# A change to a kernel

A Trainium2 kernel in raw Bass for eight cores. Each change is traced through the code before it is run; then its result is given, and at the end why.

## The inputs

From the reference program:

~~~python
kernel_name = 'mk_conv_seq_d2_conv_nchw64_778ff8'
_drawn_inputs = setup_inputs
def setup_inputs(seed: int = 0):
    np.random.seed(seed)
    _w = jnp.asarray
    def _rec_inputs():
        import jax
        import jax.numpy as jnp
        _gk = jax.random.key(seed)
        x = -0.0009438 + 1 * jax.random.normal(jax.random.fold_in(_gk, 1), (2, 64, 96, 96), jnp.float32)
        return x
    x = _rec_inputs()
    def _L0_conv_setup():
        import jax, jax.numpy as jnp
        import numpy as np
        B, C, IC, H, W = (2, 64, 32, 96, 96)
        key = jax.random.key(seed)
        ks = jax.random.split(key, 8)
        s_in = 1.0 / np.sqrt(C)
        s_ic = 1.0 / np.sqrt(IC)
        return {'x': jax.random.normal(ks[0], (B, C, H, W), dtype=jnp.float32), 'Wg': jax.random.uniform(ks[1], (IC, C), jnp.float32, -s_in, s_in), 'bg': jax.random.uniform(ks[2], (IC,), jnp.float32, -s_in, s_in), 'Wt': jax.random.uniform(ks[3], (IC, C), jnp.float32, -s_in, s_in), 'bt': jax.random.uniform(ks[4], (IC,), jnp.float32, -s_in, s_in), 'Wp': jax.random.uniform(ks[5], (IC, C), jnp.float32, -s_in, s_in), 'bp': jax.random.uniform(ks[6], (IC,), jnp.float32, -s_in, s_in), 'Wo': jax.random.uniform(ks[7], (C, IC), jnp.float32, -s_ic, s_ic), 'bo': jax.random.uniform(jax.random.fold_in(key, 9), (C,), jnp.float32, -s_ic, s_ic)}
    _L0_conv_all = _L0_conv_setup()
    _L0_conv_in = {k: v for k, v in _L0_conv_all.items() if k in ('Wg', 'bg', 'Wt', 'bt', 'Wp', 'bp', 'Wo', 'bo', )}
    del _L0_conv_all
    def _L1_conv_setup():
        import jax, jax.numpy as jnp
        import numpy as np
        key = jax.random.key(seed)
        ks = jax.random.split(key, 7)
        B, C, H, W = (4, 64, 64, 64)
        C8 = C // 8
        return {'x': jax.random.normal(ks[0], (B, C, H, W), dtype=jnp.float32), 'Wq': jax.random.normal(ks[1], (C8, C), dtype=jnp.float32) * 0.05, 'bq': jax.random.normal(ks[2], (C8,), dtype=jnp.float32) * 0.05, 'Wk': jax.random.normal(ks[3], (C8, C), dtype=jnp.float32) * 0.05, 'bk': jax.random.normal(ks[4], (C8,), dtype=jnp.float32) * 0.05, 'Wv': jax.random.normal(ks[5], (C, C), dtype=jnp.float32) * 0.05, 'bv': jax.random.normal(ks[6], (C,), dtype=jnp.float32) * 0.05}
    _L1_conv_all = _L1_conv_setup()
    _L1_conv_in = {k: v for k, v in _L1_conv_all.items() if k in ('Wq', 'bq', 'Wk', 'bk', 'Wv', 'bv', )}
    del _L1_conv_all
    return {
        "x": x,
        "L0_conv_Wg": _L0_conv_in["Wg"],
        "L0_conv_bg": _L0_conv_in["bg"],
        "L0_conv_Wt": _L0_conv_in["Wt"],
        "L0_conv_bt": _L0_conv_in["bt"],
        "L0_conv_Wp": _L0_conv_in["Wp"],
        "L0_conv_bp": _L0_conv_in["bp"],
        "L0_conv_Wo": _L0_conv_in["Wo"],
        "L0_conv_bo": _L0_conv_in["bo"],
        "L1_conv_Wq": _L1_conv_in["Wq"],
        "L1_conv_bq": _L1_conv_in["bq"],
        "L1_conv_Wk": _L1_conv_in["Wk"],
        "L1_conv_bk": _L1_conv_in["bk"],
        "L1_conv_Wv": _L1_conv_in["Wv"],
        "L1_conv_bv": _L1_conv_in["bv"],
    }
def setup_inputs(seed=0):
    import zlib
    import numpy as np
    out = dict(_drawn_inputs(seed))
    spreads = {}
    factors = {'L0_conv_bt': 4.802, 'L0_conv_bp': 8.0, 'L1_conv_bq': 8.0, 'L1_conv_bk': 8.0}
    for name, (base, spread) in spreads.items():
        noise = np.random.default_rng([zlib.crc32(name.encode()), seed]).standard_normal(out[name].shape)
        drawn = base * np.exp(spread * noise) if base else spread * noise
        out[name] = jnp.asarray(drawn.astype(out[name].dtype))
    for name, factor in factors.items():
        out[name] = (out[name] * factor).astype(out[name].dtype)
    return out
~~~

## The kernel

This version passes the check below. Parts that the changes do not touch are left out, as marked.

~~~python
from contextlib import ExitStack
import concourse.bass as bass
from concourse import mybir
F32 = mybir.dt.float32
F32R = mybir.dt.float32r
ALU = mybir.AluOpType
ACT = mybir.ActivationFunctionType
AX = mybir.AxisListType
CORES = 8
C = 64
D = 32
DQ = 8
BANK = 512
K = 128
P3 = 3 * D
W_T, W_P, W_QK = 0, 2 * P3, 4 * P3
W_G = W_QK + 4 * D
W_V = W_G + 2 * D
W_O = W_V + 2 * C
W_BG = W_O + 4 * C
W_BV = W_BG + D
W_BT = W_BV + C
W_BP, W_BQK, W_BO = W_BT + 1, W_BT + 2, W_BT + 3
W_LOW, W_BLOW = W_BT + 4, W_BT + 5
W_COLS = W_BT + 6
def attention_kernel(nc, x, wpack, out):
    H = x.shape[1]
    N = 2 * H
    OWN = out.shape[1]
    T = N // 128
    TH = T // 2
    CH = H // BANK
    assert H % BANK == 0 and N % 128 == 0
    PARTS = CH
    PW = H // PARTS
    AU = -(-H // (2 * BANK))
    AW = [H // (4 * AU) * 2 + 2 * (u < H % (4 * AU) // 4) for u in range(AU)]
    A_AT = [2 * sum(AW[:u]) for u in range(AU)]
    A_UNITS = T * AU
    A_LEAD = 3
    assert 2 * sum(AW) == H and max(AW) <= BANK
    UW = 3 * BANK
    THIRDS = N // (2 * UW)
    QW = UW // 4
    QZ = BANK - QW
    ZE = 4
    P_SLOTS = 4
    TT = T // THIRDS
    B_UNITS = THIRDS * T * 2
    assert THIRDS * 2 * UW == N
    X1 = H // QW
    X_SETS = X1 // 4
    X_SET = H // X_SETS
    VT = 4
    V_JOBS = TH // VT
    CHANGE = [("qk", 0), ("qk", 1), ("qk", 2), ("v", 0), *[("x1", k) for k in range(4, 8)], ("qk", 3), ("v", 1),
              ("x1", 8), ("x1", 9), ("qk", 4), ("x1", 10), ("qk", 5), ("x1", 11), ("qk", 6), ("qk", 7), ("v", 2),
              ("qk", 8), ("qk", 9), ("scores", 0), ("qk", 10), ("qk", 11)]
    QK_BANKS = 3
    V_EARLY = sum(name == "v" for name, _ in CHANGE)
    V_AFTER = {j: V_EARLY + j - 1 for j in range(1, 1 + V_JOBS - V_EARLY)}
    assert X1 == 12 and V_JOBS % V_EARLY == 0
    BLOCKS = N // BANK
    OWN_BLOCKS = OWN // BANK
    EXTRA = OWN - OWN_BLOCKS * BANK
    assert OWN_BLOCKS == 2 and 0 < EXTRA <= 128
    first_a, first_b = list(range(3)), list(range(CH, CH + 3))
    others = [k for k in range(BLOCKS) if k not in first_a + first_b]
    others.sort(key=lambda k: k % CH // (CH // 3))
    CHUNKS = [first_a[:2], first_b[:2], [first_a[2], first_b[2]]] + [others[k:k + 2] for k in range(0, len(others), 2)]
    NJ = len(CHUNKS)
    OWN_CHUNKS = 3
    JW = 2 * BANK
    X_RING = 2
    P_EARLY, P_LATE = 2, 4
    P_RING = P_EARLY + P_LATE
    KEPT = 12
    PIECES = [(k, c) for k in range(OWN_BLOCKS) for c in range(2)]
    PW1 = BANK // 2
    BUFFERS = 3
    GT1 = 4
    GROUPS = [range(t, t + GT1) for t in range(0, T - GT1, GT1)] + [range(T - 4, T - 2), range(T - 2, T - 1), range(T - 1, T)]
    NG = len(GROUPS)
    GROUP_OF = {t: i for i, tiles in enumerate(GROUPS) for t in tiles}
    assert T % GT1 == 0 and KEPT % GT1 == 0
    FLUSHES = [range(t, t + 8) for t in range(0, T - 8, 8)] + [range(T - 8, T - 2), range(T - 2, T)]
    NF = len(FLUSHES)
    FLUSH_OF = {t: i for i, tiles in enumerate(FLUSHES) for t in tiles}
    FLUSH_AFTER = {(tiles.stop + 1, 7 if tiles.stop < T - 2 else 4): i for i, tiles in enumerate(FLUSHES[:-1])}
    FILL_AFTER = {}
    for t in range(T - 1):
        tiles = GROUPS[GROUP_OF[t]]
        late, n = t >= T - 8, t - tiles.start
        for piece in range(len(PIECES)):
            if n == 0:
                at = tiles.stop, 5 + piece
            elif late and len(tiles) == GT1:
                at = tiles.stop + (n + 1) // 2, (0, 0, 4, 0)[n] + piece
            else:
                at = tiles.stop + n, piece if late else 2 * piece
            assert at not in FILL_AFTER
            FILL_AFTER[at] = (t, piece)
    assert list(FILL_AFTER) == sorted(FILL_AFTER)
    SLOTS = []
    for t in range(T):
        for j in range(NJ):
            SLOTS.append(("scores", t, j))
            if (t, j) in FLUSH_AFTER:
                SLOTS.append(("flush", FLUSH_AFTER[t, j], 0))
    SLOTS.append(("flush", NF - 1, 0))
    ctx = ExitStack()
    with ctx:
        def sb(name, shape, dt=F32, stack=ctx):
            return stack.enter_context(nc.sbuf_tensor(name, shape, dt))
        def sem(name):
            return ctx.enter_context(nc.semaphore(name))
        w = sb("w", [128, W_COLS])
        w_half = sb("w_half", [128, 2, P3])
        ident = sb("ident", [128, 128])
        ones = sb("ones", [128, D])
        warm = sb("warm", [128, 128])
        warm_exp = sb("warm_exp", [128, 1])
        x_sb = sb("x_sb", [128, H])
        th = sb("th", [K, N], F32R)
        psd = sb("psd", [K, N], F32R)
        with ExitStack() as l0:
            ph = sb("ph", [K, N], F32R, l0)
            gT = sb("gT", [128, T * D], F32, l0)
            part = sb("part", [128, T, AU], F32, l0)
            negmax = sb("negmax", [128, T], F32, l0)
            nmh = sb("nmh", [128, T], F32R, l0)
            nml = sb("nml", [128, T], F32, l0)
            nmT = sb("nmT", [TT, THIRDS, 2, 128], F32R, l0)
            with ExitStack() as pass_a:
                absd = sb("absd", [128, AU, 2, BANK], F32, pass_a)
                raw = sb("raw", [P3, 2, BANK], F32, pass_a)
            with ExitStack() as pass_b:
                p0 = sb("p0", [128, P_SLOTS, UW], F32, pass_b)
                psum_p = sb("psum_p", [128, 2, 2, 4, QW], F32, pass_b)
                z_sb = sb("z_sb", [128, 2, QW], F32, pass_b)
                yn = sb("yn", [128, 2 * THIRDS, QW], F32, pass_b)
        with ExitStack() as l1:
            vT = sb("vT", [128, T * C], F32, l1)
            p1_early = sb("p1_early", [128, P_EARLY, 2, JW], F32, l1)
            p1_third = sb("p1_third", [128, X_RING, JW], F32, l1)
            p1_extra = sb("p1_extra", [128, KEPT, 2, EXTRA], F32, l1)
            vw = sb("vw", [128, KEPT, OWN_CHUNKS, C], F32, l1)
            negm = sb("negm", [128, 2, GT1, NJ], F32, l1)
            ssum = sb("ssum", [128, 2, GT1, NJ], F32, l1)
            factor = sb("factor", [128, 2, GT1, NJ], F32, l1)
            scaled = sb("scaled", [128, 2, GT1, NJ], F32, l1)
            least = sb("least", [128, 2, GT1], F32, l1)
            tile_sum = sb("tile_sum", [128, 2, GT1], F32, l1)
            inv = sb("inv", [128, 2, GT1], F32, l1)
            weight = sb("weight", [128, GT1, OWN_CHUNKS], F32, l1)
            with ExitStack() as change:
                qk_hi = sb("qk_hi", [128, QK_BANKS, QW], F32R, change)
# ... lines 158 to 160 left out
        ps = ctx.enter_context(nc.psum_tensor("ps", [128, 8, BANK], F32))
# ... lines 162 to 167 left out
        late_hi, late_lo, g_done = sem("late_hi"), sem("late_lo"), sem("g_done")
        nm_done, nm_hi, nm_lo, nm_t, nm_copied = (sem(n) for n in ("nm_done", "nm_hi", "nm_lo", "nm_t", "nm_copied"))
        nm_in = [sem(f"nm_in{k}") for k in range(THIRDS)]
        st_mm, p_exp, p_summed, p_used = sem("st_mm"), sem("p_exp"), sem("p_summed"), sem("p_used")
        y_copied, z_mm, z_copied, z_inv, y_done = (sem(n) for n in ("y_copied", "z_mm", "z_copied", "z_inv", "y_done"))
        wo_mm, x1_done = sem("wo_mm"), sem("x1_done")
# ... lines 174 to 183 left out
        def job_bank(k):
            return (k - len(jobs)) % 8
        GT = 3
        BLOCK_UNITS = BANK // 128 * AU
        AT_UNIT = {}
# ... lines 189 to 192 left out
        for k in range(THIRDS - 1):
            AT_UNIT[AU * TT * (k + 1) + 18] = ("maxima", k)
        free = [BLOCK_UNITS * k + 18 for k in range(BLOCKS) if BLOCK_UNITS * k + 18 not in AT_UNIT]
        for k in range(TH // GT):
            AT_UNIT[free[k]] = ("g", GT * k)
        A_ORDER = [("diff", 0)]
        issued, since = 1, BANK
        for g in range(A_UNITS):
            since = 0 if g in AT_UNIT else since + 1
            lead = min(A_LEAD - 1 if since < 3 else A_LEAD, 1 + g // 2)
            ahead = range(issued, min(g + lead + 1, A_UNITS))
            issued += len(ahead)
            A_ORDER += [("sum", g)] + ([AT_UNIT[g]] if since == 0 else []) + [("diff", k) for k in ahead]
        RING = [item for item in A_ORDER if item[0] != "sum"]
        LATE = [item for item in RING if item[0] in ("theta", "phi")]
        stacks = {"theta": (th, W_T, 1, W_BT), "phi": (ph, W_P, 2, W_BP)}
        def ring_banks(d):
            return ps[:, 4 * (d % 2) + 2:4 * (d % 2) + 4, :]
        def stack_weights(name, k):
            half = k // CH
            return w[:, stacks[name][1] + half * P3:stacks[name][1] + (half + 1) * P3]
        def block_of_x(k):
            return x_sb[:, k % CH * BANK:(k % CH + 1) * BANK]
        def split_target(name, c):
            if name in ("sum", "diff"):
                at = int(name == "diff") * H + c * BANK
                return psd[0:P3, at:at + BANK], 2, W_BP if name == "sum" else None
            dst, _, lo, bias = stacks[name]
            return dst[0:P3, c * BANK:(c + 1) * BANK], lo, bias
        def by_array(g):
            return g % (2 * T) // 2 % ZE == ZE - 1
        def unit(g):
            return ps[:, 3 * (g % 2):3 * (g % 2) + 3, :]
        def v_bank(k):
            return ps[:, 7 if k <= V_EARLY else 6 + (k - V_EARLY - 1) % 2, :]
        def buffer(r):
            return ps[:, 2 * (r % BUFFERS):2 * (r % BUFFERS) + 2, :]
        def count(r, kind):
            return sum(s[0] == kind for s in SLOTS[:r + 1])
        def place(t):
            return GROUP_OF[t] % 2, t - GROUPS[GROUP_OF[t]].start
        def p1(t):
            return p1_early[:, t % P_RING] if t % P_RING < P_EARLY else p1_late[:, t % P_RING - P_EARLY]
        block = ctx.enter_context(nc.Block())
        @block.sync
        def _(sp):
# ... lines 239 to 241 left out
            for third in range(THIRDS):
                if third < THIRDS - 1:
                    sp.wait_ge(d_read, RING.index(("maxima", third)) + 1)
                else:
                    sp.wait_ge(nm_copied, 1)
                for k in range(2):
                    sp.dma_start(th[P3 + k:P3 + k + 1, third * TT * 128:(third + 1) * TT * 128].bitcast(F32)
                                 .rearrange("a (t n) -> a t n", n=128),
                                 nmT[:, third, k, :].bitcast(F32)).then_inc(nm_in[third], 16)
            def move(dst, group, at, end):
                h = group % 2
                return sp.dma_start(dst[0:D, h * H + at:h * H + end].bitcast(F32),
                                    qk[D * group:D * group + D, at:end].bitcast(F32))
            sp.wait_ge(q_zero, 1)
            for k in range(X_SETS):
# ... lines 257 to 263 left out
            parts = [(k * BANK, (k + 1) * BANK, own_added, k + 1) for k in range(OWN_BLOCKS)]
            parts += [(OWN_BLOCKS * BANK, OWN, flush_added, NF)]
            for at, end, done, n in parts:
                sp.wait_ge(done, n)
                sp.dma_start(out[:, at:end], x_sb[:, at:end]).then_inc(result_out, 16)
            sp.wait_ge(result_out, 16 * len(parts))
        @block.tensor
        def _(pe):
# ... lines 272 to 275 left out
            pe.wait_ge(w_half_done, 4)
            for k, (name, c) in enumerate(jobs):
                if k >= 8:
                    pe.wait_ge(proj_lo, k - 7)
                if name == "sum":
                    pe.wait_ge(x_in[c], 16)
                lhs = w_half[:, int(name == "diff"), :] if name in ("sum", "diff") else stack_weights(name, c)
                nc.tensor.matmul(ps[0:P3, job_bank(k), :], lhs, block_of_x(c), start=True, stop=True).then_inc(proj_mm, 1)
            pe.wait_ge(rest_zero, 2)
            def half_unit(k, g, banks):
                t, u = divmod(g, AU)
                for c in range(2):
                    col = A_AT[u] + c * AW[u]
                    mm = nc.tensor.matmul(banks[:, c, 0:AW[u]], th[:, t * 128:(t + 1) * 128],
                                          psd[:, k * H + col:k * H + col + AW[u]], start=True, stop=True)
                return mm
            for n, (name, k) in enumerate(A_ORDER):
                if name == "sum":
                    if k >= 2:
                        pe.wait_ge(s_max, k - 1)
                    half_unit(0, k, ps[:, 4 * (k % 2):4 * (k % 2) + 2, :]).then_inc(s_mm, 1)
                    continue
                d = RING.index((name, k))
                if d >= 2:
                    pe.wait_ge(d_read, d - 1)
                banks = ring_banks(d)
                if name == "diff":
                    if k % BLOCK_UNITS == 0 and k >= 2 * BLOCK_UNITS:
                        pe.wait_ge(late_lo, LATE.index(("theta", k // BLOCK_UNITS)) + 1)
                    if k < 2:
                        pe.wait_ge(proj_lo, len(jobs) - (0 if k else 4))
                    mm = half_unit(1, k, banks)
                elif name == "maxima":
                    pe.wait_ge(ident_done, 1)
                    pe.wait_ge(nm_lo, k + 1)
                    nc.tensor.transpose(banks[0:TT, 0, 0:128], nmh[:, k * TT:(k + 1) * TT].bitcast(F32), ident[:, :])
                    mm = nc.tensor.transpose(banks[0:TT, 0, 128:256], nml[:, k * TT:(k + 1) * TT], ident[:, :])
                elif name == "g":
                    for t in range(GT):
                        mm = nc.tensor.matmul(banks[:, 0, t * 2 * D:(t + 1) * 2 * D],
                                              x_sb[:, (k + t) * 128:(k + t + 1) * 128], w[:, W_G:W_G + 2 * D],
                                              start=True, stop=True)
                else:
                    mm = nc.tensor.matmul(banks[0:P3, 0, :], stack_weights(name, k), block_of_x(k),
                                          start=True, stop=True)
                mm.then_inc(d_mm, 1)
            pe.wait_ge(s_max, A_UNITS)
            pe.wait_ge(d_read, len(RING))
            pe.wait_ge(late_lo, len(LATE))
            pe.wait_ge(ones_rows, 1)
            pe.wait_ge(ones_done, 1)
            pe.wait_ge(g_done, 1)
            def scores0(g):
                third, i = divmod(g, 2 * T)
                t, h = divmod(i, 2)
                if i == 0:
                    pe.wait_ge(nm_in[third], 32)
                for c in range(3):
                    at = (third * 2 + h) * UW + c * BANK
                    mm = nc.tensor.matmul(unit(g)[:, c, :], ph[:, t * 128:(t + 1) * 128], th[:, at:at + BANK],
                                          start=True, stop=True)
                mm.then_inc(st_mm, 1)
            def products0(g):
                i = g % (2 * T)
                t = i // 2
                for q in range(4):
                    mm = nc.tensor.matmul(ps[D * q:D * q + D, 6 + g % 2, 0:QW], gT[:, t * D:(t + 1) * D],
                                          p0[:, g % P_SLOTS, q * QW:(q + 1) * QW],
                                          start=(i < 2), stop=False, skip_group_check=True)
                if by_array(g):
                    for q in range(4):
                        mm = nc.tensor.matmul(ps[D * q:D * q + D, 6 + g % 2, QW:BANK], ones[:, :],
                                              p0[:, g % P_SLOTS, (q + 1) * QW - QZ:(q + 1) * QW],
                                              start=False, stop=False, skip_group_check=True)
                mm.then_inc(p_used, 1)
            def column_sums(third):
                pe.wait_ge(p_summed, (third + 1) * 2 * T)
                pe.wait_ge(y_copied, third + 1)
                for u in range(2):
                    for q in range(4):
                        nc.tensor.matmul(ps[D * q:D * q + D, 6 + u, QW:BANK], ones[:, :],
                                         psum_p[:, third % 2, u, q, QW - QZ:QW],
                                         start=False, stop=True, skip_group_check=True)
                for u in range(2):
                    for q in range(4):
                        mm = nc.tensor.matmul(ps[D * q:D * q + D, 6 + u, 0:QW - QZ], ones[:, :],
                                              psum_p[:, third % 2, u, q, 0:QW - QZ],
                                              start=True, stop=True, skip_group_check=True)
                mm.then_inc(z_mm, 1)
            def project_out(k):
                if k >= 4:
                    pe.wait_ge(x1_done, k - 3)
                pe.wait_ge(y_done, 2 * THIRDS - 2 + k // 4)
                for h in range(2):
                    mm = nc.tensor.matmul(ps[C * h:C * h + C, k % 4, 0:QW],
                                          w[:, W_O + C * (k % 4):W_O + C * (k % 4 + 1)],
                                          yn[:, THIRDS * h + k // 4, :], start=True, stop=True)
                mm.then_inc(wo_mm, 1)
            scores0(0)
            scores0(1)
            k = THIRDS - 1
            pe.wait_ge(nm_lo, k + 1)
            nc.tensor.transpose(ps[0:TT, 6, 0:128], nmh[:, k * TT:(k + 1) * TT].bitcast(F32), ident[:, :])
            nc.tensor.transpose(ps[0:TT, 6, 128:256], nml[:, k * TT:(k + 1) * TT], ident[:, :]).then_inc(nm_t, 1)
            for g in range(B_UNITS):
                third, i = divmod(g, 2 * T)
                pe.wait_ge(p_exp, g + 1)
                if g + 2 < B_UNITS:
                    scores0(g + 2)
                if third and i == 0:
                    continue
                if third and i == 1:
                    column_sums(third - 1)
                    pe.wait_ge(z_copied, third)
                    products0(g - 1)
                if g == 0:
                    pe.wait_ge(nm_copied, 1)
                products0(g)
                if g == B_UNITS - 2:
                    project_out(0)
            def project_qk(k):
                if k >= QK_BANKS:
                    pe.wait_ge(qk_done, k - QK_BANKS + 1)
                pe.wait_ge(x1_done, k + 1)
                nc.tensor.matmul(ps[:, 4 + k % QK_BANKS, 0:QW], w[:, W_QK:W_QK + 4 * D],
                                 x_sb[:, k * QW:(k + 1) * QW], start=True, stop=True).then_inc(qk_mm, 1)
            def project_v(k):
                if k == V_EARLY + 1:
                    pe.wait_ge(qk_done, X1)
                elif k:
                    pe.wait_ge(v_out, k if k <= V_EARLY else k - 1)
                pe.wait_ge(x1_done, -(-(k + 1) * VT * 128 // QW))
                for t in range(VT):
                    mm = nc.tensor.matmul(v_bank(k)[:, t * 2 * C:(t + 1) * 2 * C],
                                          x_sb[:, (k * VT + t) * 128:(k * VT + t + 1) * 128],
                                          w[:, W_V:W_V + 2 * C], start=True, stop=True)
                mm.then_inc(v_mm, 1)
            for k in range(1, 4):
                project_out(k)
            column_sums(THIRDS - 1)
            def scores1(r):
                _, t, j = SLOTS[r]
                if t == 0 and j in (0, 3, 6):
                    pe.wait_ge(q_in[j // 3], 16 * (3 if j == 0 else 2))
                for c in range(2):
                    at = CHUNKS[j][c] * BANK
                    mm = nc.tensor.matmul(buffer(r)[:, c, :], th[:, t * 128:(t + 1) * 128], psd[:, at:at + BANK],
                                          start=True, stop=True)
                mm.then_inc(t_mm, 1)
            for name, k in CHANGE:
                if name == "x1":
                    project_out(k)
                elif name == "qk":
                    if k == 2:
                        pe.wait_ge(z_copied, THIRDS)
                    project_qk(k)
                elif name == "v":
                    project_v(k)
                else:
                    scores1(k)
            def fill(t, piece):
                k, c = PIECES[piece]
                if piece == 0:
                    pe.wait_ge(*((vw_done, GROUP_OF[t] + 1) if t < T - 1 else (last_vw_done, 1)))
                for h in range(2):
                    mm = nc.tensor.matmul(ps[C * h:C * h + C, 6 + k, c * PW1:(c + 1) * PW1], vw[:, t % KEPT, h, :],
                                          p1(t)[:, h, k * BANK + c * PW1:k * BANK + (c + 1) * PW1],
                                          start=(t == 0 and c == 0), stop=(t == T - 1), skip_group_check=True)
                mm.then_inc(fill_mm, 1)
            for r, (kind, t, j) in enumerate(SLOTS):
                if r >= BUFFERS:
                    if SLOTS[r - BUFFERS][0] == "scores":
                        pe.wait_ge(t_exp, count(r - BUFFERS, "scores"))
                    else:
                        pe.wait_ge(flush_added, count(r - BUFFERS, "flush"))
                if kind == "flush":
                    tiles = FLUSHES[t]
                    pe.wait_ge(extra_kept, tiles.stop)
                    pe.wait_ge(vw_done, GROUP_OF[min(tiles.stop, T - 1) - 1] + 1)
                    for n in tiles:
                        if n == T - 1:
                            for piece in range(len(PIECES)):
                                fill(T - 1, piece)
                        for h in range(2):
                            mm = nc.tensor.matmul(buffer(r)[C * h:C * h + C, 0, 0:EXTRA], vw[:, n % KEPT, 2, :],
                                                  p1_extra[:, n % KEPT, h, :], start=(n == tiles.start),
                                                  stop=(n == tiles.stop - 1))
                    mm.then_inc(flush_mm, 1)
                    continue
                if t == 0 and j == 2:
                    pe.wait_ge(qk_done, X1)
                if t == 0 and j in V_AFTER:
                    project_v(V_AFTER[j])
                if t == 1 and j == 0:
                    pe.wait_ge(k_in, 32)
                    pe.wait_ge(v_out, V_JOBS)
                if r:
                    scores1(r)
                if (t, j) in FILL_AFTER:
                    fill(*FILL_AFTER[t, j])
        @block.scalar
        def _(act):
            act.wait_ge(warm_zero, 1)
            nc.scalar.activation(warm_exp[:, :], warm[:, 0:1], ACT.Exp)
            act.wait_ge(w_in, 16)
            for k, (name, c) in enumerate(jobs):
                dst, _, bias = split_target(name, c)
                act.wait_ge(proj_mm, k + 1)
                if bias is None:
                    ins = nc.scalar.activation(dst, ps[0:P3, job_bank(k), :], ACT.Copy)
                else:
                    ins = nc.scalar.activation(dst, ps[0:P3, job_bank(k), :], ACT.Identity, bias=w[0:P3, bias:bias + 1])
                ins.then_inc(proj_hi, 1)
            def maxima_out(k, bank):
                return nc.scalar.activation(nmT[:, k], bank[0:TT, 0:256].rearrange("p (r n) -> p r n", r=2), ACT.Copy)
            for d, (name, k) in enumerate(RING):
                act.wait_ge(d_mm, d + 1)
                banks = ring_banks(d)
                if name == "diff":
                    u = k % AU
                    if k >= AU:
                        act.wait_ge(s_max, k - AU + 1)
                    nc.scalar.activation(absd[:, u, :, 0:AW[u]], banks[:, :, 0:AW[u]], ACT.Abs).then_inc(d_read, 1)
                elif name == "maxima":
                    maxima_out(k, banks[:, 0, :]).then_inc(d_read, 1)
                elif name == "g":
                    nc.scalar.activation(
                        gT[:, :].rearrange("p (h t d) -> p h t d", h=2, d=D)[:, :, k:k + GT, :],
                        banks[:, 0, 0:2 * GT * D].rearrange("p (t h d) -> p h t d", h=2, d=D), ACT.Copy)\
                        .then_inc(d_read, 1)
                else:
                    n = LATE.index((name, k))
                    bias = stacks[name][3]
                    if n >= 2:
                        act.wait_ge(late_lo, n - 1)
                    nc.scalar.activation(raw[:, n % 2, :], banks[0:P3, 0, :], ACT.Identity,
                                         bias=w[0:P3, bias:bias + 1]).then_inc(d_read, 1)
            def products_out(third):
                act.wait_ge(p_used, (third + 1) * 2 * T)
                nc.scalar.activation(yn[:, third * 2:third * 2 + 2, :], ps[:, 6:8, 0:QW], ACT.Copy).then_inc(y_copied, 1)
            def sums_out(third):
                act.wait_ge(z_mm, third + 1)
                if third:
                    act.wait_ge(y_done, 2 * third)
                nc.scalar.activation(z_sb[:, :, 0:QW - QZ], ps[:, 6:8, 0:QW - QZ], ACT.Copy)
                nc.scalar.activation(z_sb[:, :, QW - QZ:QW], ps[:, 6:8, QW:BANK], ACT.Copy).then_inc(z_copied, 1)
            for g in range(B_UNITS):
                third, i = divmod(g, 2 * T)
                if g == 2:
                    act.wait_ge(nm_t, 1)
                    maxima_out(THIRDS - 1, ps[:, 6, :]).then_inc(nm_copied, 1)
                if third and i == 2:
                    products_out(third - 1)
                if third and i == 4:
                    sums_out(third - 1)
                act.wait_ge(st_mm, g + 1)
                if g >= P_SLOTS:
                    act.wait_ge(p_used, g - P_SLOTS + 1)
                    act.wait_ge(p_summed, g - P_SLOTS + 1)
                nc.scalar.activation(p0[:, g % P_SLOTS, :], unit(g).rearrange("p a n -> p (a n)"), ACT.Exp)\
                    .then_inc(p_exp, 1)
            products_out(THIRDS - 1)
            sums_out(THIRDS - 1)
            def qk_high(k):
                act.wait_ge(qk_mm, k + 1)
                if k >= QK_BANKS:
                    act.wait_ge(qk_done, k - QK_BANKS + 1)
                nc.scalar.activation(qk_hi[:, k % QK_BANKS, :], ps[:, 4 + k % QK_BANKS, 0:QW], ACT.Identity,
                                     bias=w[:, W_BLOW:W_BLOW + 1], scale=w[:, W_LOW:W_LOW + 1]).then_inc(qk_hi_done, 1)
            def v_copy(k):
                act.wait_ge(v_mm, k + 1)
                nc.scalar.activation(vT[:, :].rearrange("p (h t d) -> p h t d", h=2, d=C)[:, :, k * VT:(k + 1) * VT, :],
                                     v_bank(k).rearrange("p (t h d) -> p h t d", h=2, d=C), ACT.Copy).then_inc(v_out, 1)
            for name, k in CHANGE:
                if name == "qk":
                    qk_high(k)
                elif name == "v":
                    v_copy(k)
            def factors(i):
                act.wait_ge(m_diff, i + 1)
                f = factor[:, i % 2, 0:len(GROUPS[i]), :]
                nc.scalar.activation(f, f, ACT.Exp).then_inc(m_exp, 1)
            def last_factors():
                s = (NG - 1) % 2
                act.wait_ge(m_min, NG)
                act.wait_ge(vw_done, NG - 2)
                nc.scalar.activation(factor[:, s, 0, :], negm[:, s, 0, :], ACT.Exp, bias=least[:, s, 0:1], scale=-1.0)\
                    .then_inc(m_exp, 1)
            for r, (kind, t, j) in enumerate(SLOTS):
                if kind == "flush":
                    continue
                s, n = place(t)
                if t and j == 0 and n == 0:
                    factors(GROUP_OF[t] - 1)
                    if GROUP_OF[t] >= 2:
                        act.wait_ge(m_scaled, GROUP_OF[t] - 1)
                act.wait_ge(t_max, count(r, "scores"))
                scores = buffer(r).rearrange("p a n -> p (a n)")
                if j < 2:
                    if j == 0 and t == P_EARLY:
                        act.wait_ge(k_in, 32)
                    if j == 0 and t >= P_RING:
                        act.wait_ge(fill_mm, len(PIECES) * (t - P_RING + 1))
                    to = p1(t)[:, j, :]
                elif j == 2:
                    if t >= X_RING:
                        act.wait_ge(extra_kept, t - X_RING + 1)
                    to = p1_third[:, t % X_RING, :]
                else:
                    to = scores
                nc.scalar.activation(to, scores, ACT.Exp, bias=negm[:, s, n, j:j + 1],
                                     accum_out=ssum[:, s, n, j:j + 1]).then_inc(t_exp, 1)
                if t == 0 and j + 1 in V_AFTER:
                    v_copy(V_AFTER[j + 1])
            last_factors()
        @block.vector
        def _(dve):
            nc.vector.memset(warm[:, :], 0.0).then_inc(warm_zero, 1)
            dve.wait_ge(w_in, 16)
            for h in range(2):
                r = slice(C * h, C * h + C)
                wp = w[r, W_P + h * P3:W_P + (h + 1) * P3]
                for k in range(2):
                    nc.vector.tensor_scalar(w_half[r, k, :], wp, -0.5 if h and k else 0.5, None, ALU.mult)\
                        .then_inc(w_half_done, 1)
            for k, (name, c) in enumerate(jobs):
                dst, lo, bias = split_target(name, c)
                r = slice(D * lo, D * lo + D)
                dve.wait_ge(proj_hi, k + 1)
                if bias is None:
                    ins = nc.vector.tensor_tensor(dst[r, :], ps[r, job_bank(k), :], dst[r, :].bitcast(F32), ALU.subtract)
                else:
                    ins = nc.vector.scalar_tensor_tensor(
                        out=dst[r, :], in0=ps[r, job_bank(k), :], scalar=w[r, bias:bias + 1],
                        in1=dst[r, :].bitcast(F32), op0=ALU.add, op1=ALU.subtract)
                ins.then_inc(proj_lo, 1)
            def maxima(k):
                cols = slice(k * TT, (k + 1) * TT)
                dve.wait_ge(s_max, AU * TT * (k + 1))
                nc.vector.tensor_reduce(negmax[:, cols], part[:, cols, :], AX.X, ALU.max, negate=True).then_inc(nm_done, 1)
                dve.wait_ge(nm_done, k + 1)
                nc.vector.tensor_copy(nmh[:, cols], negmax[:, cols]).then_inc(nm_hi, 1)
                dve.wait_ge(nm_hi, k + 1)
                nc.vector.tensor_tensor(nml[:, cols], negmax[:, cols], nmh[:, cols].bitcast(F32), ALU.subtract)\
                    .then_inc(nm_lo, 1)
            for g in range(A_UNITS):
                t, u = divmod(g, AU)
                dve.wait_ge(s_mm, g + 1)
                dve.wait_ge(d_read, RING.index(("diff", g)) + 1)
                d = absd[:, u, :, 0:AW[u]]
                nc.vector.tensor_tensor_reduce(
                    out=d, in0=ps[:, 4 * (g % 2):4 * (g % 2) + 2, 0:AW[u]], in1=d, scale=1.0, scalar=-3.0e38,
                    op0=ALU.add, op1=ALU.max, accum_out=part[:, t, u:u + 1]).then_inc(s_max, 1)
                if t % TT == 0 and t and u == 1:
                    maxima(t // TT - 1)
            maxima(THIRDS - 1)
            def normalise(third, u):
                n = 2 * third + u + 1
                dve.wait_ge(z_copied, third + 1)
                dve.wait_ge(y_copied, third + 1)
                nc.vector.reciprocal(z_sb[:, u, :], z_sb[:, u, :]).then_inc(z_inv, 1)
                dve.wait_ge(z_inv, n)
                y = yn[:, third * 2 + u, :]
                nc.vector.tensor_tensor(y, y, z_sb[:, u, :], ALU.mult).then_inc(y_done, 1)
            for g in range(B_UNITS):
                third, i = divmod(g, 2 * T)
                if third and i in (4, 6):
                    normalise(third - 1, i // 2 - 2)
                dve.wait_ge(p_exp, g + 1)
                n = QW - QZ if by_array(g) else QW
                mine = p0[:, g % P_SLOTS, :].rearrange("p (q n) -> p q n", q=4)[:, :, 0:n]
                total = psum_p[:, third % 2, g % 2, :, 0:n]
                if i < 2:
                    if third >= 2:
                        dve.wait_ge(z_mm, third - 1)
                    nc.vector.tensor_copy(total, mine).then_inc(p_summed, 1)
                else:
                    dve.wait_ge(p_summed, g - 1)
                    nc.vector.tensor_tensor(total, mine, total, ALU.add).then_inc(p_summed, 1)
            def add_x(k):
                dve.wait_ge(wo_mm, k + 1)
                xs = x_sb[:, k * QW:(k + 1) * QW]
                nc.vector.scalar_tensor_tensor(out=xs, in0=ps[:, k % 4, 0:QW], scalar=w[:, W_BO:W_BO + 1],
                                               in1=xs, op0=ALU.add, op1=ALU.add).then_inc(x1_done, 1)
            def chunk_max(r):
                _, t, j = SLOTS[r]
                s, n = place(t)
                dve.wait_ge(t_mm, count(r, "scores"))
                nc.vector.tensor_reduce(negm[:, s, n, j:j + 1], buffer(r).rearrange("p a n -> p (a n)"),
                                        AX.X, ALU.max, negate=True).then_inc(t_max, 1)
            def qk_split(k):
                dve.wait_ge(qk_hi_done, k + 1)
                nc.vector.scalar_tensor_tensor(
                    out=qk[:, k * QW:(k + 1) * QW], in0=ps[:, 4 + k % QK_BANKS, 0:QW], scalar=w[:, W_BQK:W_BQK + 1],
                    in1=qk_hi[:, k % QK_BANKS, :].bitcast(F32), op0=ALU.add, op1=ALU.subtract).then_inc(qk_done, 1)
# ... lines 671 to 686 left out
            def group_min(i):
                n = len(GROUPS[i])
                dve.wait_ge(t_max, GROUPS[i].stop * NJ)
                nc.vector.tensor_reduce(least[:, i % 2, 0:n], negm[:, i % 2, 0:n, :], AX.X, ALU.min).then_inc(m_min, 1)
            def invert(i):
                n = len(GROUPS[i])
                dve.wait_ge(m_sum, i + 1)
                if i >= 2:
                    dve.wait_ge(vw_done, i - 1)
                nc.vector.reciprocal(inv[:, i % 2, 0:n], tile_sum[:, i % 2, 0:n]).then_inc(m_inv, 1)
            def inverse(i):
                n = len(GROUPS[i])
                dve.wait_ge(m_scaled, i + 1)
                nc.vector.tensor_reduce(tile_sum[:, i % 2, 0:n], scaled[:, i % 2, 0:n, :], AX.X, ALU.add).then_inc(m_sum, 1)
                invert(i)
            def last_inverse():
                s = (NG - 1) % 2
                dve.wait_ge(m_exp, NG)
                dve.wait_ge(t_exp, T * NJ)
                nc.vector.tensor_tensor_reduce(out=scaled[:, s, 0, :], in0=factor[:, s, 0, :], in1=ssum[:, s, 0, :],
                                               scale=1.0, scalar=0.0, op0=ALU.mult, op1=ALU.add,
                                               accum_out=tile_sum[:, s, 0:1]).then_inc(m_sum, 1)
                invert(NG - 1)
            def weigh_last_v():
                s = (NG - 1) % 2
                dve.wait_ge(m_inv, NG)
                dve.wait_ge(v_done, V_JOBS // V_EARLY)
                for j in range(OWN_CHUNKS):
                    ins = nc.vector.tensor_scalar(vw[:, (T - 1) % KEPT, j, :], vT[:, (T - 1) * C:T * C],
                                                  factor[:, s, 0, j:j + 1], inv[:, s, 0:1], ALU.mult, ALU.mult)
                ins.then_inc(last_vw_done, 1)
            def add_own(k):
                dve.wait_ge(fill_mm, len(PIECES) * (T - 1) + 2 * (k + 1))
                xs = x_sb[:, k * BANK:(k + 1) * BANK]
                nc.vector.tensor_tensor(xs, ps[:, 6 + k, :], xs, ALU.add).then_inc(own_added, 1)
# ... lines 722 to 742 left out
        def _(pool):
# ... lines 744 to 766 left out
            pool.wait_ge(d_read, RING.index(("g", TH - GT)) + 1)
            pool.wait_ge(late_lo, len(LATE))
            tiles = gT[:, :].rearrange("p (t d) -> p t d", d=D)
            nc.gpsimd.tensor_tensor(tiles, tiles, w[:, W_BG:W_BG + D].unsqueeze(1).broadcast_to((128, T, D)), ALU.add)\
# ... lines 771 to 774 left out
            def differences(i):
                n, s = len(GROUPS[i]), i % 2
                pool.wait_ge(m_min, i + 1)
                if i >= 2:
                    pool.wait_ge(vw_done, i - 1)
                nc.gpsimd.tensor_tensor(factor[:, s, 0:n, :], least[:, s, 0:n].unsqueeze(2).broadcast_to((128, n, NJ)),
                                        negm[:, s, 0:n, :], ALU.subtract).then_inc(m_diff, 1)
            def scale_sums(i):
                n, s = len(GROUPS[i]), i % 2
                pool.wait_ge(m_exp, i + 1)
                pool.wait_ge(t_exp, GROUPS[i].stop * NJ)
                nc.gpsimd.tensor_tensor(scaled[:, s, 0:n, :], factor[:, s, 0:n, :], ssum[:, s, 0:n, :], ALU.mult)\
                    .then_inc(m_scaled, 1)
            def weigh_v(i):
# ... lines 789 to 797 left out
                if tiles.start >= KEPT:
                    pool.wait_ge(flush_mm, FLUSH_OF[tiles.stop - 1 - KEPT] + 1)
                    pool.wait_ge(fill_mm, len(PIECES) * (tiles.stop - KEPT))
                nc.gpsimd.tensor_tensor(
                    vw[:, at:at + n, :, :],
# ... lines 803 to 811 left out
            for t in range(T):
# ... lines 813 to 817 left out
                if t >= KEPT:
                    pool.wait_ge(flush_mm, FLUSH_OF[t - KEPT] + 1)
                pool.wait_ge(t_exp, t * NJ + OWN_CHUNKS)
                nc.gpsimd.tensor_copy(p1_extra[:, t % KEPT, :, :],
                                      p1_third[:, t % X_RING, :].rearrange("p (h n) -> p h n", h=2)[:, :, 0:EXTRA])\
# ... lines 823 to 834 left out
        for at, W, b, low in ((D * half, Wq, bq, 1), (D * (2 + half), Wk, bk, 2)):
# ... lines 836 to 850 left out
def kernel(**inputs):
# ... lines 852 to 855 left out
    B, _, HH, WW = a["x"].shape
    N = HH * WW
# ... lines 858 to 871 left out
    aps = [nc.dram_tensor(n, v.shape, mybir.dt.from_np(v.dtype), kind="ExternalInput").ap() for n, v in maps[0].items()]
    out = nc.dram_tensor("out", (2 * C, own // 2), F32, kind="ExternalOutput").ap()
# ... lines 874 to 879 left out
~~~

## The check

Each version is built for the chip and then run in the instruction-level simulator with its race detector on. The run must end, and the outputs must be finite and agree with the reference within bounds. A version can fail by a data race, a semaphore race, a deadlock, NaN or inf, wrong values, a read of memory that it has not written, or a refusal by the build. The simulator fills memory that was never written with NaN and refuses most reads of bytes that still belong to an earlier tile.

## Change 1, to the kernel above

~~~diff
--- before.py
+++ after.py
@@ -74,39 +74,33 @@
     X_RING = 2
     P_EARLY, P_LATE = 2, 4
     P_RING = P_EARLY + P_LATE
-    KEPT = 12
+    KEPT = 8
     PIECES = [(k, c) for k in range(OWN_BLOCKS) for c in range(2)]
     PW1 = BANK // 2
     BUFFERS = 3
     GT1 = 4
-    GROUPS = [range(t, t + GT1) for t in range(0, T - GT1, GT1)] + [range(T - 4, T - 2), range(T - 2, T - 1), range(T - 1, T)]
+    GROUPS = [range(0, 1), range(1, 2), range(2, 4)] + [range(t, t + GT1) for t in range(GT1, T - GT1, GT1)]
+    GROUPS += [range(T - 4, T - 2), range(T - 2, T - 1), range(T - 1, T)]
     NG = len(GROUPS)
     GROUP_OF = {t: i for i, tiles in enumerate(GROUPS) for t in tiles}
     assert T % GT1 == 0 and KEPT % GT1 == 0
-    FLUSHES = [range(t, t + 8) for t in range(0, T - 8, 8)] + [range(T - 8, T - 2), range(T - 2, T)]
+    FLUSHES = [range(t, t + GT1) for t in range(0, T, GT1)]
     NF = len(FLUSHES)
     FLUSH_OF = {t: i for i, tiles in enumerate(FLUSHES) for t in tiles}
-    FLUSH_AFTER = {(tiles.stop + 1, 7 if tiles.stop < T - 2 else 4): i for i, tiles in enumerate(FLUSHES[:-1])}
-    FILL_AFTER = {}
+    FLUSH_AT = {min(tiles.stop + GT1, T - 2): i for i, tiles in enumerate(FLUSHES[:-1])}
+    READY = 6
+    FILL_AFTER, at = {}, 0
     for t in range(T - 1):
-        tiles = GROUPS[GROUP_OF[t]]
-        late, n = t >= T - 8, t - tiles.start
+        ready = GROUPS[GROUP_OF[t]].stop * NJ + READY
         for piece in range(len(PIECES)):
-            if n == 0:
-                at = tiles.stop, 5 + piece
-            elif late and len(tiles) == GT1:
-                at = tiles.stop + (n + 1) // 2, (0, 0, 4, 0)[n] + piece
-            else:
-                at = tiles.stop + n, piece if late else 2 * piece
-            assert at not in FILL_AFTER
-            FILL_AFTER[at] = (t, piece)
-    assert list(FILL_AFTER) == sorted(FILL_AFTER)
+            at = max(at + (2 if ready < (T - 4) * NJ else 1), ready)
+            FILL_AFTER[divmod(at, NJ)] = (t, piece)
     SLOTS = []
     for t in range(T):
+        if t in FLUSH_AT:
+            SLOTS.append(("flush", FLUSH_AT[t], 0))
         for j in range(NJ):
             SLOTS.append(("scores", t, j))
-            if (t, j) in FLUSH_AFTER:
-                SLOTS.append(("flush", FLUSH_AFTER[t, j], 0))
     SLOTS.append(("flush", NF - 1, 0))
     ctx = ExitStack()
     with ctx:
@@ -377,22 +371,21 @@
             pe.wait_ge(nm_lo, k + 1)
             nc.tensor.transpose(ps[0:TT, 6, 0:128], nmh[:, k * TT:(k + 1) * TT].bitcast(F32), ident[:, :])
             nc.tensor.transpose(ps[0:TT, 6, 128:256], nml[:, k * TT:(k + 1) * TT], ident[:, :]).then_inc(nm_t, 1)
-            for g in range(B_UNITS):
-                third, i = divmod(g, 2 * T)
-                pe.wait_ge(p_exp, g + 1)
-                if g + 2 < B_UNITS:
-                    scores0(g + 2)
-                if third and i == 0:
-                    continue
-                if third and i == 1:
+            for pair in range(B_UNITS // 2):
+                third, t = divmod(pair, T)
+                for g in (2 * pair, 2 * pair + 1):
+                    pe.wait_ge(p_exp, g + 1)
+                    if g + 2 < B_UNITS:
+                        scores0(g + 2)
+                if pair == 0:
+                    pe.wait_ge(nm_copied, 1)
+                if third and t == 0:
                     column_sums(third - 1)
                     pe.wait_ge(z_copied, third)
-                    products0(g - 1)
-                if g == 0:
-                    pe.wait_ge(nm_copied, 1)
-                products0(g)
-                if g == B_UNITS - 2:
+                products0(2 * pair)
+                if pair == B_UNITS // 2 - 1:
                     project_out(0)
+                products0(2 * pair + 1)
             def project_qk(k):
                 if k >= QK_BANKS:
                     pe.wait_ge(qk_done, k - QK_BANKS + 1)
@@ -452,10 +445,12 @@
                     tiles = FLUSHES[t]
                     pe.wait_ge(extra_kept, tiles.stop)
                     pe.wait_ge(vw_done, GROUP_OF[min(tiles.stop, T - 1) - 1] + 1)
+                    if t == NF - 1:
+                        for n in (T - 2, T - 1):
+                            for piece in range(len(PIECES)):
+                                if (n, piece) not in FILL_AFTER.values():
+                                    fill(n, piece)
                     for n in tiles:
-                        if n == T - 1:
-                            for piece in range(len(PIECES)):
-                                fill(T - 1, piece)
                         for h in range(2):
                             mm = nc.tensor.matmul(buffer(r)[C * h:C * h + C, 0, 0:EXTRA], vw[:, n % KEPT, 2, :],
                                                   p1_extra[:, n % KEPT, h, :], start=(n == tiles.start),
@@ -526,7 +521,7 @@
                     maxima_out(THIRDS - 1, ps[:, 6, :]).then_inc(nm_copied, 1)
                 if third and i == 2:
                     products_out(third - 1)
-                if third and i == 4:
+                if third and i == 3:
                     sums_out(third - 1)
                 act.wait_ge(st_mm, g + 1)
                 if g >= P_SLOTS:
~~~

### Trace

**1. The diff, hunk by hunk.**
- `KEPT` 12 → 8: ring length of `p1_extra` and `vw`, and the addresses of everything allocated after them.
- `GROUPS`: early groups [0], [1], [2,3]; changes group indices, the slot parity `place(t)`, and the counts on `vw_done`, `m_*`.
- `FLUSHES`: four tiles each, issued before the scores of a tile through `FLUSH_AT`.
- `FILL_AFTER`: built from a running slot number `at`, keyed by `divmod(at, NJ)`.
- PE first-attention loop: by pairs; banks 6, 7; `p_exp`, `p_used`, `nm_copied`, `z_copied`, `y_copied`.
- Final flush: issues fills of T-2 and T-1 that are not in `FILL_AFTER.values()`.
- ACT: `sums_out` at i == 3 instead of 4.

**2. Numbers.** N = 96·96 = 9216, H = 4608 (which satisfies `X1 == 12`), T = 72, CH = 9, THIRDS = 3, UW = 1536, QW = 384, B_UNITS = 432. BLOCKS = 18; six blocks are in the first three chunks, and the other twelve make six more, so NJ = 9. There are 72·9 = 648 score slots, numbered 0 to 647. EXTRA = 128.

**3. Smaller rings move addresses. Does any l1 tensor now land on live l0 data?** In bytes from the common base, l0 holds ph 0–36864, gT to 46080, the small maxima tensors to 48384, nmT to 51456, p0 to 76032, psum_p to 100608, z_sb to 103680, yn to 112896. In l1, vT ends at 18432, p1_early at 34816, p1_third at 43008, p1_extra now at 51200, vw at 57344, the statistics near 58640, qk_hi near 63248. The declarations after qk_hi are left out.
- qk_hi and negm now lie in other p0 slots. Their first writes follow `qk_mm` or `t_mm` from matmuls issued after `column_sums(THIRDS - 1)`, which waits `p_summed` 432. The Trainium skill's TensorE page states that matmuls start and complete in program order, so the products' reads of p0 are finished as well.
- The printed l1 tensors end well below z_sb and yn.

**4. Pair loop, first trip.** Pair 0 waits `p_exp` 1, issues scores0(2), waits `p_exp` 2, issues scores0(3), then waits `nm_copied` 1. Can ACT give it? ACT at g == 2 waits only `nm_t`, whose transpose was issued before the loop, and copies bank 6. Then products0(0) and products0(1) write banks 6 and 7. ACT's exp 4 needs `p_used` 1, which this trip produces.

**5. Third boundary, pair 72.** PE waits `p_exp` 145 and 146 and issues scores0(146) and scores0(147). `column_sums(0)` waits `p_summed` 144 and `y_copied` 1. ACT at g = 146 (i = 2) runs products_out: `p_used` 144 was given by pair 71. At g = 147 (i = 3) sums_out waits `z_mm` 1, which PE posts, then gives `z_copied`. PE had issued scores0(147) beforehand, and exp 147 needs `p_used` 144, so no cycle forms. Banks 6 and 7 are separated by `pe.wait_ge(z_copied, third)`. The start flag of both first products comes after the copies.

**6. Last pair, 215.** products0(430), then project_out(0) into bank 0. Unit 430 used banks 0–2 and its exp was covered by `p_exp` 431; `y_done` 4 comes from third 1's normalisation. products0(431) follows. The later project_out(3) uses bank 3, whose reader was exp 431, also awaited.

**7. Early groups.** ssum slot 0 is reused at t = 2; ACT waits `m_scaled` 1 there. negm slot 0 is rewritten by chunk_max of tile 2: its `t_mm` implies exps of tile 1, which follow factors(0) and hence differences(0). The first fill, in banks 6 and 7, falls at slot 15 = (1,6); PE waited `v_out` 9 at (1,0), so ACT's reads of those banks are over. The DVE and pool scheduling loops and parts of weigh_v are left out; no claim rests on them.

**8. Fills against the rings, by hand.** t = 0: ready 15, slots 15, 17, 19, 21. t = 1: 24–30. t = 2: 42–48. t = 3: 50–56. t = 4: ready 78, 78–84; t = 5: 86–92; t = 6: 94–100; t = 7: 102–108. ACT overwrites p1 of tile 4 at slot 90, of tile 5 at 99, tile 6 at 108, tile 7 at 117, each after the fills. weigh_v of group [12..15] waits `fill_mm` 32, met after slot 108 = (12,0), and flush 1, which PE issues before tile 12. The extra ring at t = 8 waits flush 0, which is placed before tile 8 and whose `extra_kept` and `vw_done` waits are only for tiles 0–3.

**9. Late flushes.** Flush 15 (60–63) goes before tile 68, flush 16 (64–67) before min(72, 70) = 70, flush 17 at the end. Keys are distinct. Group [68,69] needs flush 15 and fills through tile 61, which end at slot 596.

**10. Late fills: does every piece land on a real slot?** From ready ≥ 68·9 = 612 the step is 1.
- t = 64: ready 68·9 + 6 = 618, slots 618–621. t = 65: 622–625. t = 66: 626–629. t = 67: 630–633.
- t = 68 (group stop 70): ready 636, slots 636–639. t = 69: 640–643.
- t = 70 (group [70], stop 71): ready 71·9 + 6 = 645; `at = max(at + ..., ready)` gives 645, 646, 647, 648.

divmod(648, 9) = (72, 0). No such score slot exists: `SLOTS` runs `for t in range(T)`, so the last is (71, 8). The line `if (t, j) in FILL_AFTER` never meets key (72, 0).

**11. Does the final flush pick the piece up?** It calls fill only `if (n, piece) not in FILL_AFTER.values()`. The entry `FILL_AFTER[(72, 0)] = (70, 3)` is in the dictionary, so (70, 3) counts as already placed and is skipped. For T-2 all four pieces are in the values; for T-1 none are, so four fills follow. Piece 3 of tile 70 is never issued.

**12. Consequence.** Each fill posts one `fill_mm`. The total is 72·4 − 1 = 287. `add_own(k)` waits `len(PIECES) * (T - 1) + 2 * (k + 1)`: 286 for k = 0 and 284 + 4 = 288 for k = 1. The second wait can never be met. `own_added` stays at 1, and SP waits on `own_added` 2 for the second output block. The missing product would also make part of block 1 wrong, but that result is never stored.

**13. Weighing.** The paired loop, the new rings and the address shift close on printed waits. The lost fill follows from printed arithmetic alone and holds on every schedule. No race was found ahead of it. The forecast is a hang at the end, with DVE waiting for a 288th `fill_mm` that nothing posts.

Verdict before the run: it deadlocks (chance of passing: 4 in 100).

### Result

The version deadlocked.

~~~text
DeadlockException: Deadlock detected!
simulate(): machine quiescent with 6 timeline(s) still parked — deadlock:
  Core 0: DVE is stuck at I-17885 (TensorTensor, kernel.py:716): fill_mm (Sem170) is 287 and must be >= 288. Everything found on this core that adds to it has run; PE I-9317 (Matmult, kernel.py:434) is the last in program order.
  Core 0: SP is stuck at I-87 (DMACopy, kernel.py:262): own_added (Sem173) is 1 and must be >= 2. DVE I-17885 (TensorTensor, kernel.py:716) would add 1, but DVE is stuck at it.
  Core 0: PE is stuck at I-18565 (EventSemaphore, just after kernel.py:455): barrier_Pool_Activation_PE_DVE_SP_release (Sem97) is 0 and must be >= 1. PL I-18572 (EventSemaphore) would add 4, but comes 1 instruction after I-18571, where PL is stuck.
  Core 0: ACT is stuck at I-18563 (EventSemaphore, just after kernel.py:557): barrier_Pool_Activation_PE_DVE_SP_release (Sem97) is 0 and must be >= 1. PL I-18572 (EventSemaphore) would add 4, but comes 1 instruction after I-18571, where PL is stuck.
  Core 0: PL is stuck at I-18571 (EventSemaphore, just after kernel.py:816): barrier_Pool_Activation_PE_DVE_SP_gather (Sem96) is 2 and must be >= 4. DVE I-18566 (Drain, just after kernel.py:728) would add 1, but comes 4 instructions after I-17885, where DVE is stuck; 1 more instruction would add to it.
~~~

## Trying a fix

Steps 10 to 12 found this: piece (70, 3) sits under key (72, 0), so DVE's `fill_mm` stays at 287 of 288 and SP's `own_added` at 1 of 2. The repair must store only keys of real slots, leaving that piece to the final flush.

~~~diff
--- before.py
+++ after.py
@@ -95,5 +95,6 @@
         for piece in range(len(PIECES)):
             at = max(at + (2 if ready < (T - 4) * NJ else 1), ready)
-            FILL_AFTER[divmod(at, NJ)] = (t, piece)
+            if at < T * NJ:
+                FILL_AFTER[divmod(at, NJ)] = (t, piece)
     SLOTS = []
     for t in range(T):
~~~

Slot 648 is no longer stored, so the final flush issues (70, 3) before tile 71's four pieces. The total becomes 288; block 0 is complete at 286 and block 1 at 288, as `add_own` expects. Piece 0 of tile 70 already waited for its weights, and `p1` of tile 70 has no later writer. What remains is a value error, or a fault in the closing lines that the hang hid. Chance of passing: 92 in 100.

The patched version passed the check.

The run confirms the cause and the count that the forecast gave; the patched version was not run on a chip. The patch cures the fault: the missing product and its increment are restored, no wait is added, and no part of the change is given up. "The repair must store only keys of real slots" is too strong, since the membership test in the final flush could be mended instead. The change's other hunks were not tested alone.

## Why change 1 failed

Each `fill` posts one `fill_mm`, and the final wait counts all of them; the rule is in the code. Before the change `at = tiles.stop, 5 + piece` ended tile 70's pieces at (71, 8), the last real slot; `READY = 6` starts them one later.

A chip would be harmed as well: the Trainium skill's page on hangs names an unsatisfiable semaphore wait as a cause.

The trace in hindsight. The forecast of the trace was right, and steps 10 to 12 decided it.

Step 13 says too much where it has the address shift close on printed waits, since step 3 had left the declarations after qk_hi open. Recounted: tile 4, whose group stops at 8, starts at 8·9 + 6 = 78; tile 69 ends at 643; tile 61 ends at 596.

Step 3 forms no total because declarations are left out, and step 7 leaves the DVE and pool loops open. The patched version passed the check with the address shift, the smaller rings and the paired loop in it, though none of them was tested alone. No second fault showed.

To carry over. When a computed schedule is keyed by slot and a tail loop issues whatever is absent from it, check the last entries against the real number of slots, and compare the items actually issued with the final semaphore count.
